# A change to a kernel

A Trainium2 kernel in raw Bass. Each change is traced through the code before it is run; then its result is given, and at the end why.

## The inputs

From the reference program:

~~~python
kernel_name = 'mk_recurrent_d1_jaxref_r8_4fe92c'
~~~

The reference program's inputs, by name, type and shape:

~~~text
L0_attn_x: float32 [8, 512, 128]
L0_attn_uv_w: float32 [128, 256]
L0_attn_o_w: float32 [128, 128]
L0_attn_rpe_pos_w: float32 [1, 32]
L0_attn_rpe_ln_w: float32 [3, 32]
L0_attn_rpe_ln_b: float32 [3, 32]
L0_attn_rpe_fc_w: float32 [3, 32, 32]
L0_attn_rpe_out_ln_w: float32 [32]
L0_attn_rpe_out_ln_b: float32 [32]
L0_attn_rpe_out_w: float32 [32, 128]
L0_ffn_W1: float32 [8, 128, 512]
L0_ffn_b1: float32 [8, 512]
L0_ffn_W2: float32 [8, 512, 128]
L0_ffn_b2: float32 [8, 128]
L0_ffn_Wr: float32 [128, 8]
L0_ffn_br: float32 [8]
L0_ffn_gamma: float32 [128]
L0_ffn_beta: float32 [128]
~~~

## The kernel

This version passes the check below. Parts that the changes do not touch are left out, as marked.

~~~python
from contextlib import ExitStack
import numpy as np
import concourse.bass as bass
from concourse import mybir
ALU = mybir.AluOpType
ACT = mybir.ActivationFunctionType
AX = mybir.AxisListType.X
F32 = mybir.dt.float32
F32R = mybir.dt.float32r
U32 = mybir.dt.uint32
P = 128
B, S, D = 8, 512, 128
E, F, TOPK = 8, 512, 2
R, L = 32, 3
NT = S // P
NC = S // 2 // P
KC = S // P
LC = S // P
FC = F // P
RG = P // R
PW = 2 * S // RG
GB = 4
HT = TOPK * FC
EPS = 1e-5
GAMMA = 0.99
LAYER_AT = [2, 5, 8, 10]
STEPS = 11
ROUTER_AT = B
VARIANCE_AT, ROOT_AT, LAGS_AT = 0, 2, 4
SPECTRUM_AT = [6, 7, 8, 9]
FORTH_AT = [11, 13, 15, 17, 30, 32, 34, 36]
BACK_AT = [20, 22, 24, 26, 39, 43, 47, 63]
YT_AT = [14, 18, 25, 33, 41, 49, 57]
S_AT = [23, 25, 28, 30, 42, 46, 54, 63]
TANH_AT = [20, 24, 30, 38, 45, 53, 61]
SPLIT_FROM = 5
DVE_JOBS = [
    ("w2", 0), ("eps", 3), ("spread", 3), ("layer", 3), ("w2", 1), ("products", 0), ("products", 1),
    ("w2", 2), ("sum", 0), ("products", 2), ("norm", 0),
    ("products", 3), ("sum", 1), ("split", 4), ("conv", 0), ("norm", 1), ("split", 5),
    ("result", 0), ("conv", 1), ("w2", 3), ("split", 6), ("conv", 2), ("result", 1), ("sum", 2),
    ("conv", 3), ("norm", 2), ("split", 7), ("result", 2), ("w2", 4),
    ("products", 4), ("products", 5), ("sum", 3), ("products", 6), ("norm", 3),
    ("products", 7), ("w2", 5), ("result", 3),
    ("h", 40), ("conv", 4), ("h", 41), ("sum", 4), ("h", 42), ("h", 43), ("norm", 4), ("h", 44),
    ("conv", 5), ("h", 45), ("w2", 6), ("h", 46), ("result", 4), ("h", 47), ("h", 48), ("conv", 6),
    ("h", 49), ("h", 50), ("sum", 5), ("h", 51), ("w2", 7), ("norm", 5), ("h", 52), ("h", 53), ("h", 54),
    ("result", 5), ("h", 55), ("h", 56), ("h", 57), ("h", 58), ("sum", 6), ("h", 59), ("norm", 6),
    ("h", 60), ("h", 61), ("h", 62), ("result", 6), ("h", 63),
    ("sum", 7), ("conv", 7), ("norm", 7), ("result", 7)]
POOL_JOBS = [
    ("w1", 0), ("layer", 3), ("w1", 1), ("cs", 0), ("w1", 2), ("fold", 4), ("fold", 5),
    ("spectrum", 0), ("spectrum", 1), ("root", 0), ("affine", 0),
    ("spectrum", 2), ("w1", 3), ("spectrum", 3), ("root", 1), ("affine", 1), ("fold", 6),
    ("w1", 4), ("fold", 7), ("root", 2), ("affine", 2),
    ("spectrum", 4), ("w1", 5), ("spectrum", 5), ("root", 3), ("spectrum", 6), ("affine", 3),
    ("spectrum", 7), ("w1", 6), ("root", 4), ("affine", 4), ("w1", 7), ("root", 5), ("affine", 5),
    ("root", 6), ("affine", 6), ("root", 7), ("affine", 7)]
STORES = [[], [], [], [0, 1], [2, 3], [4], [5], [6, 7]]
RELOADS = [[0, 1, 2, 3], [], [], [4, 5], [6, 7], [], [], []]
def shape_tables():
    k = (np.arange(S) + 0.5) * (2 * np.pi / (2 * S))
    n = S / 2 - 0.5 - np.arange(S // 2)
    cs = np.stack([np.cos(np.outer(n, k)), np.sin(np.outer(n, k))])
    fwd = cs.reshape(2, NC, P, S).transpose(2, 1, 0, 3)
    inv = cs.transpose(2, 0, 1).reshape(KC, P, 2, S // 2).transpose(1, 0, 2, 3)
    lag = np.arange(S)
    decay = GAMMA ** lag / S * np.where(lag == 0, 0.5, 1.0)
    al = np.stack([np.cos(np.outer(lag, k)), -np.sin(np.outer(lag, k))]) * decay[None, :, None]
    al = al.reshape(2, LC, P, S).transpose(2, 1, 0, 3)
    same = np.kron(np.eye(RG), np.ones((R, R)))
    sign = np.zeros((P, 4))
    for g, (even, odd) in enumerate([(0, 1), (2, 3), (0, 1), (2, 3)]):
        sign[g * R:(g + 1) * R, even] = 1
        sign[g * R:(g + 1) * R, odd] = 1 if g < 2 else -1
    c128 = np.concatenate([np.eye(P), same, sign], axis=1)
    rep = np.tile(np.eye(R), (1, RG))
    half = np.arange(PW)
    pos = np.stack([half, half + PW, -half, -half - PW])
    mask4 = np.kron(np.eye(RG), np.ones((1, R)))
    c4 = np.concatenate([pos, mask4], axis=1)
    c8 = np.concatenate([np.tile(np.arange(E), (B, 1)), np.eye(B), np.ones((B, P))], axis=1)
    f = np.float32
    c32 = np.zeros((R, P + PW + P))
    c32[:, 0:P] = rep
    c32[0:RG, P:] = c4
    wide = np.zeros((P, c128.shape[1] + c8.shape[1]))
    wide[:, 0:c128.shape[1]] = c128
    wide[0:B, c128.shape[1]:] = c8
    return {"fwd": fwd.reshape(P, -1).astype(f), "inv": inv.reshape(P, -1).astype(f),
            "lag": al.reshape(P, -1).astype(f), "c128": wide.astype(f), "c32": c32.astype(f)}
def build(nc, x, uv_w, o_w, pos_w, ln_w, ln_b, fc_w, out_ln_w, out_ln_b, out_w,
          W1, b1, W2, b2, Wr, br, gamma, beta, t_fwd, t_inv, t_lag, t_c128, t_c32, out):
    with ExitStack() as ctx:
        def sb(name, shape, dt=F32):
            return ctx.enter_context(nc.sbuf_tensor(name, shape, dt))
        def sem(name):
            return ctx.enter_context(nc.semaphore(name))
        NX = NR = 4
# ... lines 100 to 103 left out
        uT = sb("uT", [P, B, S])
        vt = sb("vt", [P, GB, 2, NC, D])
        pm = sb("pm", [P, 2, 2, NC, D])
        pm_hi = sb("pm_hi", [P, 2, NC, GB, D], F32R)
        pm_lo = sb("pm_lo", [P, 2, NC, GB, D], F32R)
        Y = sb("Y", [P, KC, 2, GB, D])
        prod = sb("prod", [P, 4, GB, D])
        A_sb = sb("A_sb", [P, KC, 2, D])
        cs_hi = sb("cs_hi", [P, NC, 2, S], F32R)
# ... lines 113 to 118 left out
        NH = 4
        h_ring = sb("h_ring", [P, NH, S])
        O_sb = sb("O_sb", [P, 2, S // 2])
        conv = sb("conv", [P, S])
        NY = 3
        yT = sb("yT", [P, NY, S])
# ... lines 125 to 161 left out
        minus_half = sb("minus_half", [P, 8])
        root = sb("root", [P, 8])
        layer_var = sb("layer_var", [P, 8])
        layer_r = sb("layer_r", [P, 8])
        def flat(t):
            return t.rearrange("p a b -> p (a b)")
        lag_sb = Y[:].rearrange("p a r b d -> p (a r b d)").rearrange("p (l r k) -> p l r k", l=LC, r=2)
        teto = prod[:, 0:2]
        cs_raw = inv_sb[:].rearrange("p a r i -> p (a r i)")
        uvw = O_sb[:].rearrange("p a i -> p (a i)")[:, 0:2 * D]
        b1_sb = conv[0:E, :]
        c32 = yT[:].rearrange("p a s -> p (a s)")[0:R, 0:P + PW + P]
        act, sq = flat(zb[:, 0])[:, 0:PW], flat(zb[:, 0])[:, PW:2 * PW]
# ... lines 175 to 194 left out
        bank = [ctx.enter_context(nc.psum_tensor(f"bank{n}", [P, 512], F32)) for n in range(8)]
        T_PS = bank[0:2] + bank[6:8]
        H_PS = bank[0:2]
        U_PS = OUT_PS = bank[2]
        V_PS = EO_PS = bank[3]
        R_PS = S_PS = bank[4]
        Q_PS = YT_PS = bank[5]
        RT_PS, PICK_PS = bank[0:2]
        A_PS = V_RI = bank[6:8]
# ... lines 204 to 215 left out
        xn_done = sem("xn_done")
        xT_ps, xhi_done, xrev_done, xlo_done = (
            sem("xT_ps"), sem("xhi_done"), sem("xrev_done"), sem("xlo_done"))
        uvw_split = sem("uvw_split")
        u_ps, v_ps, u_done, v_done = sem("u_ps"), sem("v_ps"), sem("u_done"), sem("v_done")
# ... lines 221 to 249 left out
        def bcast(ap, shape):
            return ap.broadcast_to(list(shape))
        @block.sync
        def _(sp):
            def load_x(n):
                if n >= NX and n < B:
                    sp.wait_ge(xn_done, n - NX + 1)
                sp.dma_start(x_ring[:, n % NX], x_v[n]).then_inc(x_in[n % NX], 16)
            def reload_x(b):
                if b >= NX:
                    sp.wait_ge(out_done[b % NX], 16)
                sp.dma_start(x_ring[:, b % NX], x_v[b]).then_inc(x_in[b % NX], 16)
            load_x(0)
            load_x(1)
            sp.dma_start(uvw, uv_w).then_inc(uvw_in, 16)
            for b in range(2, NX):
                load_x(b)
            for b in range(NX, B):
                load_x(b)
            for dst, src in ((wr_sb[:], Wr), (br8, br.partition_broadcast(B)),
                             (b1_sb, b1), (b2_sb[:], b2)):
                sp.dma_start(dst, src).then_inc(late_in, 16)
            sp.dma_start(cs_raw, t_fwd).then_inc(cs_in, 16)
            sp.dma_start(Y[:].rearrange("p a r b d -> p (a r b d)"), t_lag).then_inc(lag_in, 16)
            sp.wait_ge(idx_done, 1)
            chosen = {}
            def fetch_w1(b):
                if b >= 1:
                    sp.wait_ge(w1_split, TOPK * b)
                for j in range(TOPK):
                    chosen[b, j] = sp.value_load(idx[b:b + 1, j:j + 1], min_val=0, max_val=E - 1)
                    sp.dma_start(w1_raw[:, j, :], W1[bass.ds(chosen[b, j], 1), :, :]
                                 .rearrange("e d f -> d (e f)")).then_inc(w1_in, 16)
            def fetch_w2(b):
                if b >= 2:
                    sp.wait_ge(w2_mm, HT * (b - 1))
                for j in range(TOPK):
                    e = sp.value_load(idx[b:b + 1, j:j + 1], min_val=0, max_val=E - 1)
                    sp.dma_start(w2_s[:, b % 2, j], w2_v[bass.ds(e, 1), :, :, :]
                                 .rearrange("e p c d -> p (e c) d")).then_inc(w2_in[b % 2], 16)
            fetch_w1(0)
            fetch_w2(0)
            for dst, src in ((ow_sb[:], o_w), (gam[:], gamma.partition_broadcast(P)),
                             (bet[:], beta.partition_broadcast(P))):
                sp.dma_start(dst, src).then_inc(last_in, 16)
            sp.wait_ge(xn_done, B)
            for b in range(B):
                if b + 1 < B:
                    fetch_w1(b + 1)
                    fetch_w2(b + 1)
                for n in STORES[b]:
                    sp.wait_ge(res_done, n + 1)
                    sp.dma_start(out_v[n], x_ring[:, n % NX]).then_inc(out_done[n % NX], 16)
                for n in RELOADS[b]:
                    reload_x(n)
                if b == 0:
                    sp.wait_ge(cs_split, 1)
                    sp.dma_start(inv_sb[:].rearrange("p a r i -> p (a r i)"), t_inv).then_inc(inv_in, 16)
            for n in range(NX):
                sp.wait_ge(out_done[n], 16 * (B // NX))
        @block.scalar
        def _(act_e):
            for dst, src in ((c128[:], t_c128),):
                act_e.dma_start(dst, src).then_inc(consts_in, 16)
            for dst, src in ((c32, t_c32), (l0, pos_w.rearrange("a r -> (a r)").partition_broadcast(RG)),
                             (rows8[0:L], ln_w), (rows8[L:2 * L], ln_b),
                             (rows8[2 * L:2 * L + 1], out_ln_w.unsqueeze(0)),
                             (rows8[2 * L + 1:2 * L + 2], out_ln_b.unsqueeze(0)),
                             (fcow[:, 0:L * R].rearrange("f (l j) -> f l j", l=L),
                              fc_w.rearrange("l f j -> f l j")),
                             (fcow[:, L * R:L * R + D], out_w)):
                act_e.dma_start(dst, src).then_inc(rpe_in, 16)
            def xn_hi(b):
                act_e.wait_ge(xT_ps, b + 1)
                nc.scalar.activation(xT_hi[:, b, :], T_PS[b % NR][:], ACT.Copy,
                                     accum_out=xsum[:, b:b + 1]).then_inc(xhi_done, 1)
                if b >= NR:
                    act_e.wait_ge(v_ps, b - NR + 1)
                nc.scalar.activation(xR_hi[:, b % NR], T_PS[b % NR][:, S - 1:S // 2 - 1:-1],
                                     ACT.Copy).then_inc(xrev_done, 1)
            def layer_square(n):
                act_e.wait_ge(hc_ps, n + 1)
                nc.scalar.activation(sq, R_PS[:, 0:PW], ACT.Square).then_inc(sq_done, 1)
                nc.scalar.activation(hc, R_PS[:, 0:PW], ACT.Copy).then_inc(hc_done, 1)
            def layer_silu(n):
                scale, bias = (n, L + n) if n < L else (2 * L, 2 * L + 1)
                act_e.wait_ge(nrm_done, n + 1)
                nc.scalar.activation(act, nrm, ACT.Silu, bias=lnT[:, bias:bias + 1],
                                     scale=lnT[:, scale:scale + 1]).then_inc(act_done, 1)
            def router_exponentials():
                act_e.wait_ge(nmax_done, 1)
                nc.scalar.activation(ex[:], logit[:], ACT.Exp, bias=nmax,
                                     accum_out=esum).then_inc(exp_done, 1)
                act_e.wait_ge(gap_done, 1)
                nc.scalar.activation(e1, gap, ACT.Exp).then_inc(exp2_done, 1)
            def silu_uv(b):
                act_e.wait_ge(u_ps, b + 1)
                nc.scalar.activation(uT[:, b, :], U_PS[:], ACT.Silu).then_inc(u_done, 1)
                act_e.wait_ge(v_ps, b + 1)
                if b >= GB:
                    act_e.wait_ge(pm_done, b - GB + 1)
                nc.scalar.activation(vt[:, b % GB].rearrange("p r c d -> p (r c d)"), V_PS[:],
                                     ACT.Silu).then_inc(v_done, 1)
            for b in range(STEPS):
                if b - 1 in LAYER_AT:
                    layer_square(LAYER_AT.index(b - 1))
                if b == ROUTER_AT + 1:
                    router_exponentials()
                if 1 <= b <= B:
                    xn_hi(b - 1)
                if 3 <= b < B + 3:
                    silu_uv(b - 3)
                if b - 2 in LAYER_AT:
                    layer_silu(LAYER_AT.index(b - 2))
                if b == ROUTER_AT + 1:
                    act_e.wait_ge(cs_in, 16)
                    nc.scalar.activation(cs_hi[:].rearrange("p c r k -> p (c r k)"), cs_raw,
                                         ACT.Copy).then_inc(cs_hi_done, 1)
            def lag_rows():
                act_e.wait_ge(teto_ps, 1)
                for n in range(2):
                    nc.scalar.activation(teto[:, n].rearrange("p q d -> p (q d)"),
                                         A_PS[n][:], ACT.Copy).then_inc(teto_done, 1)
            def filter_read():
                act_e.wait_ge(A_ps, 1)
                for m in range(2):
                    nc.scalar.activation(A_sb[:, 2 * m:2 * m + 2].rearrange("p a r d -> p (a r d)"),
                                         A_PS[m][:], ACT.Copy).then_inc(A_done, 1)
            def w1_upper(b):
                act_e.wait_ge(w1_in, 16 * TOPK * (b + 1))
                if b == 1:
                    act_e.wait_ge(v_ps, B)
                if b >= 2:
                    act_e.wait_ge(h_ps, HT * (b - 1))
                for j in range(TOPK):
                    nc.scalar.activation(w1_hi[:, b % 2, j], w1_raw[:, j], ACT.Copy).then_inc(w1_hi_done, 1)
            def gelu(n):
                b, j, c = n // HT, n % HT // FC, n % FC
                act_e.wait_ge(h_ps, n + 1)
                if n >= NH:
                    act_e.wait_ge(w2_mm, n - NH + 1)
                nc.scalar.activation(h_ring[:, n % NH], H_PS[n % 2][:], ACT.Gelu,
                                     bias=b1_sel[:, c, j, b:b + 1]).then_inc(h_done, 1)
                if b >= SPLIT_FROM:
                    if n == HT * SPLIT_FROM:
                        act_e.wait_ge(vim_ps, KC * B // GB)
                    nc.scalar.activation(h_hi[:, n % NH], H_PS[n % 2][:], ACT.Gelu,
                                         bias=b1_sel[:, c, j, b:b + 1]).then_inc(h_hi_done, 1)
            def experts_out(b):
                act_e.wait_ge(w2_mm, HT * (b + 1))
                if b >= NY:
                    act_e.wait_ge(y_ps, b - NY + 1)
                nc.scalar.activation(yT[:, b % NY], OUT_PS[:], ACT.Identity,
                                     bias=b2_mix[:, b:b + 1]).then_inc(yT_done, 1)
            def odd_part(b):
                act_e.wait_ge(eo_ps, b + 1)
                if b >= 2:
                    act_e.wait_ge(eo_read, b - 1)
                nc.scalar.activation(O_sb[:, b % 2], EO_PS[:, S // 2:S], ACT.Copy).then_inc(O_done, 1)
            def gate_tanh(b):
                act_e.wait_ge(zg_done, b + 1)
                if b >= 2:
                    act_e.wait_ge(res_done, b - 1)
                nc.scalar.activation(th[:, b % 2], zb[:, b % 2], ACT.Tanh, scale=0.5).then_inc(th_done, 1)
            w1_upper(0)
            act_e.wait_ge(sel_done, 1)
            layer_square(L)
            for n in range(HT * B + 2):
                if n < HT * B:
                    gelu(n)
                    if n % HT == 0 and n // HT + 1 < B:
                        w1_upper(n // HT + 1)
                if n % HT == 1 and n >= HT:
                    experts_out(n // HT - 1)
                if n - 2 == ROOT_AT:
                    layer_silu(L)
# ... lines 426 to 435 left out
        def _(pool):
            steps = [0]
            def step(ins):
                steps[0] += 1
                ins.then_inc(pool_step, 1)
                pool.wait_ge(pool_step, steps[0])
            def inverse_root(out_r, var, n):
                step(nc.gpsimd.tensor_scalar(root[:, 0:n], var, EPS, None, ALU.add))
                return nc.gpsimd.tensor_tensor(out_r, root[:, 0:n], minus_half[:, 0:n], ALU.pow)
            def gate_root(b):
                pool.wait_ge(ystats_done, b + 1)
                pool.wait_ge(*((rstd_done, B) if b == 0 else (yrstd_done, b)))
                inverse_root(yrstd[:], ymv[:, :, 1], NT).then_inc(yrstd_done, 1)
            def layer_root(n):
                pool.wait_ge(varT_done, n + 1)
                if n >= 1:
                    pool.wait_ge(layer_r_done, n)
                nc.gpsimd.tensor_tensor(layer_r[:], layer_var[:], minus_half[:], ALU.pow).then_inc(
                    layer_r_done, 1)
            def rows_root(b):
                pool.wait_ge(stats_done, b + 1)
                if b >= 1:
                    pool.wait_ge(rstd_done, b)
                inverse_root(rstd[:, b], mv[:, b, :, 1], NT).then_inc(rstd_done, 1)
            def fold(b):
                pool.wait_ge(v_done, b + 1)
                if b >= 2:
                    pool.wait_ge(pm_split, b - 1)
                nc.gpsimd.tensor_tensor(pm[:, b % 2, 0], vt[:, b % GB, 0], vt[:, b % GB, 1], ALU.add)
                nc.gpsimd.tensor_tensor(pm[:, b % 2, 1], vt[:, b % GB, 0], vt[:, b % GB, 1],
                                        ALU.subtract).then_inc(pm_done, 1)
            def spectrum(q):
                pool.wait_ge(vim_read, q + 1)
                if q == KC:
                    pool.wait_ge(eo_ps, GB)
                nc.gpsimd.tensor_tensor(Y[:, q % KC, 0], prod[:, 0], prod[:, 2], ALU.subtract)
                nc.gpsimd.tensor_tensor(Y[:, q % KC, 1], prod[:, 1], prod[:, 3],
                                        ALU.add).then_inc(Y_done, 1)
            def w1_lower(b):
                for j in range(TOPK):
                    pool.wait_ge(w1_hi_done, TOPK * b + j + 1)
                    nc.gpsimd.tensor_tensor(w1_lo[:, b % 2, j], w1_raw[:, j], w1_hi[:, b % 2, j],
                                            ALU.subtract).then_inc(w1_split, 1)
            def gate_affine(b):
                if b == 0:
                    pool.wait_ge(last_in, 16 * 3)
                pool.wait_ge(z_done, b + 1)
                step(nc.gpsimd.tensor_tensor(zb[:, b % 2], zb[:, b % 2],
                                             bcast(gam[:].unsqueeze(1), [P, NT, D]), ALU.mult))
                nc.gpsimd.tensor_tensor(zb[:, b % 2], zb[:, b % 2],
                                        bcast(bet[:].unsqueeze(1), [P, NT, D]),
                                        ALU.add).then_inc(zg_done, 1)
            def cs_lower():
                pool.wait_ge(cs_hi_done, 1)
                nc.gpsimd.tensor_tensor(cs_lo[:].rearrange("p c r k -> p (c r k)"), cs_raw,
                                        cs_hi[:].rearrange("p c r k -> p (c r k)"),
                                        ALU.subtract).then_inc(cs_split, 1)
            step(nc.gpsimd.memset(minus_half[:], -0.5))
            for b in range(STEPS):
                if b < B:
                    rows_root(b)
                if 5 <= b < GB + 5:
                    fold(b - 5)
                if b - 1 in LAYER_AT:
                    layer_root(LAYER_AT.index(b - 1))
            jobs = {"w1": w1_lower, "layer": layer_root, "spectrum": spectrum, "fold": fold, "root": gate_root,
                    "affine": gate_affine}
            for what, n in POOL_JOBS:
                if what == "cs":
                    cs_lower()
                else:
                    jobs[what](n)
        @block.vector
        def _(dve):
            steps = [0]
            def step(ins):
                steps[0] += 1
                ins.then_inc(dve_step, 1)
                dve.wait_ge(dve_step, steps[0])
            def row_stats(src, st, out_mv):
                for t in range(NT):
                    last = nc.vector.bn_stats(st[:, t], src[:, t])
                step(last)
                for t in range(NT):
                    last = nc.vector.bn_aggr(out_mv[:, t], st[:, t])
                return last
            def x_stats(b):
                dve.wait_ge(x_in[b % NX], 16 * (b // NX + 1))
                if b >= 1:
                    dve.wait_ge(stats_done, b)
                row_stats(x_ring[:, b % NX], stats, mv[:, b]).then_inc(stats_done, 1)
            def normalize(b):
                dve.wait_ge(rstd_done, b + 1)
                if b >= 2:
                    dve.wait_ge(xT_ps, b - 1)
                for t in range(NT):
                    last = nc.vector.tensor_scalar(xn[:, b % 2, t], x_ring[:, b % NX, t],
                                                   mv[:, b, t, 0:1], rstd[:, b, t:t + 1],
                                                   ALU.subtract, ALU.mult)
                last.then_inc(xn_done, 1)
            def normalize_again(b):
                dve.wait_ge(x_in[b % NX], 16 * (B // NX + b // NX + 1))
                for t in range(NT):
                    last = nc.vector.tensor_scalar(yb[:, b % 2, t], x_ring[:, b % NX, t],
                                                   mv[:, b, t, 0:1], rstd[:, b, t:t + 1],
                                                   ALU.subtract, ALU.mult)
                last.then_inc(xn2_done, 1)
            def w2_scale(b):
                dve.wait_ge(w2_in[b % 2], 16 * TOPK * (b // 2 + 1))
                if b == 0:
                    dve.wait_ge(sel_done, 1)
                if b < SPLIT_FROM:
                    for j in range(TOPK):
                        last = nc.vector.tensor_scalar(w2_s[:, b % 2, j], w2_s[:, b % 2, j],
                                                       cw_all[:, j, b:b + 1], None, ALU.mult)
                else:
                    if b == SPLIT_FROM:
                        dve.wait_ge(vim_ps, KC * B // GB)
                    for j in range(TOPK):
                        last = nc.vector.tensor_scalar(w2_hi[:, b % 2, j], w2_s[:, b % 2, j],
# ... lines 556 to 562 left out
            def h_lower(n):
                dve.wait_ge(h_hi_done, n - HT * SPLIT_FROM + 1)
                if n == HT * SPLIT_FROM:
                    dve.wait_ge(vim_ps, KC * B // GB)
                nc.vector.tensor_tensor(h_lo[:, n % NH], h_ring[:, n % NH], h_hi[:, n % NH],
                                        ALU.subtract).then_inc(h_split, 1)
            def xn_lo(b):
                dve.wait_ge(xrev_done, b + 1)
                nc.vector.tensor_tensor(xT_lo[:, b, :], T_PS[b % NR][:], xT_hi[:, b, :],
                                        ALU.subtract)
                if b >= NR:
                    dve.wait_ge(v_ps, b - NR + 1)
                nc.vector.tensor_tensor(xR_lo[:, b % NR], T_PS[b % NR][:, S - 1:S // 2 - 1:-1],
                                        xR_hi[:, b % NR], ALU.subtract).then_inc(xlo_done, 1)
            def split_fold(b):
                dve.wait_ge(pm_done, b + 1)
                if b == GB:
                    dve.wait_ge(vim_ps, KC)
                step(nc.vector.tensor_copy(pm_hi[:, :, :, b % GB, :], pm[:, b % 2]))
                nc.vector.tensor_tensor(pm_lo[:, :, :, b % GB, :], pm[:, b % 2],
                                        pm_hi[:, :, :, b % GB, :], ALU.subtract).then_inc(pm_split, 1)
            def layer_eps(n):
                dve.wait_ge(var_ps, n + 1)
                nc.vector.tensor_scalar(layer_var[:], Q_PS[:, 0:8], EPS, None, ALU.add).then_inc(varT_done, 1)
            def layer_spread(n):
                dve.wait_ge(layer_r_done, n + 1)
                nc.vector.tensor_copy(root_b.rearrange("p (q j) -> p q j", j=R),
                                      bcast(layer_r[:].unsqueeze(2), [P, 8, R])).then_inc(root_b_done, 1)
            def layer_norm(n):
                dve.wait_ge(root_ps, n + 1)
                dve.wait_ge(hc_done, n + 1)
                nc.vector.tensor_tensor(nrm, Q_PS[:, PW:2 * PW], hc, ALU.mult).then_inc(nrm_done, 1)
            def position_weights():
                dve.wait_ge(rpe_in, 16 * 8)
                dve.wait_ge(consts_in, 16)
                nc.vector.tensor_copy(rows32.rearrange("r (g j) -> r g j", g=RG),
                                      bcast(rows8.unsqueeze(1), [8, RG, R]))
                step(nc.vector.tensor_reduce(lmean[:, 0:1], l0, AX, ALU.add))
                step(nc.vector.tensor_scalar(lmean[:, 1:2], lmean[:, 0:1], -1.0 / R, None, ALU.mult))
                step(nc.vector.tensor_scalar(l0c, l0, lmean[:, 1:2], None, ALU.add))
                nc.vector.tensor_tensor(L0.rearrange("r (g j) -> r g j", g=RG),
                                        bcast(l0c.unsqueeze(1), [RG, RG, R]),
                                        mask4.rearrange("r (g j) -> r g j", g=RG), ALU.mult)
                nc.vector.tensor_scalar(same32[:], same, 1.0 / R, None, ALU.mult).then_inc(rpe_ready, 1)
# ... lines 607 to 618 left out
            def router_mean():
                dve.wait_ge(xhi_done, B)
                nc.vector.tensor_scalar(xmean[:], xsum[:], 1.0 / S, None, ALU.mult).then_inc(xmean_done, 1)
            def router_logits():
                dve.wait_ge(logit_ps, 1)
                step(nc.vector.tensor_tensor(logit[:], RT_PS[0:B, 0:E], br8, ALU.add))
                step(nc.vector.tensor_reduce(rx[:, 0:1], logit[:], AX, ALU.max))
                nc.vector.tensor_scalar(nmax, rx[:, 0:1], -1.0, None, ALU.mult).then_inc(nmax_done, 1)
            def router_top():
                dve.wait_ge(exp_done, 1)
                step(nc.vector.reciprocal(rx[:, 3:4], esum))
                step(nc.vector.tensor_scalar(rw[:], ex[:], rx[:, 3:4], None, ALU.mult))
                step(nc.vector.max(top8[:], rw[:]))
                nc.vector.tensor_tensor(gap, top8[:, 1:2], top8[:, 0:1], ALU.subtract).then_inc(gap_done, 1)
                nc.vector.max_index(idx[:], top8[:], rw[:]).then_inc(idx_done, 1)
                dve.wait_ge(idx_done, 1)
                step(nc.vector.tensor_copy(idxf[:], idx[:]))
                for j in range(TOPK):
                    nc.vector.tensor_scalar(onehot[:, j], iota8, idxf[:, j:j + 1], None, ALU.is_equal)
            def router_mix():
                dve.wait_ge(exp2_done, 1)
                step(nc.vector.tensor_scalar(rx[:, 6:7], e1, 1.0, None, ALU.add))
                step(nc.vector.reciprocal(cw[:, 0:1], rx[:, 6:7]))
                step(nc.vector.tensor_tensor(cw[:, 1:2], e1, cw[:, 0:1], ALU.mult))
                for j in range(TOPK):
                    nc.vector.tensor_scalar(diag[:, j], ident8, cw[:, j:j + 1], None, ALU.mult)
                step(nc.vector.tensor_scalar(ex[:], onehot[:, 0], cw[:, 0:1], None, ALU.mult))
                nc.vector.scalar_tensor_tensor(out=onehot[:, 2], in0=onehot[:, 1], scalar=cw[:, 1:2],
                                               in1=ex[:], op0=ALU.mult, op1=ALU.add).then_inc(pick_done, 1)
            def router_picks():
                dve.wait_ge(pickT_ps, 1)
                nc.vector.tensor_copy(selT[:].rearrange("e q b -> e (q b)"),
                                      RT_PS[0:E, 64:64 + 3 * B]).then_inc(pickT_done, 1)
                dve.wait_ge(sel_ps, 1)
                n1 = FC * TOPK * B
                o = 64 + n1
                nc.vector.tensor_copy(b1_sel[:].rearrange("p c j b -> p (c j b)"), PICK_PS[:, 64:64 + n1])
                nc.vector.tensor_copy(b2_mix[:], PICK_PS[:, o:o + B])
                nc.vector.tensor_copy(cw_all[:].rearrange("p j b -> p (j b)"),
                                      PICK_PS[:, o + B:o + 3 * B]).then_inc(sel_done, 1)
            for b in range(STEPS):
                if b < B:
                    x_stats(b)
                if b == 1:
                    dve.wait_ge(uvw_in, 16)
                    step(nc.vector.tensor_copy(uvw_hi[:], uvw))
                    nc.vector.tensor_tensor(uvw_lo[:], uvw, uvw_hi[:], ALU.subtract).then_inc(uvw_split, 1)
                if 1 <= b <= B:
                    normalize(b - 1)
                if b - 2 in LAYER_AT:
                    layer_spread(LAYER_AT.index(b - 2))
                if b == ROUTER_AT + 1:
                    router_logits()
                if 2 <= b < B + 2:
                    xn_lo(b - 2)
                if b == LAYER_AT[0] - 1:
                    position_weights()
                if b == LAYER_AT[0]:
                    position_matrices()
                if b == ROUTER_AT:
                    router_mean()
                if b == ROUTER_AT + 1:
                    router_top()
                if b == ROUTER_AT + 2:
                    router_mix()
                    router_picks()
                if b - 2 in LAYER_AT:
                    layer_norm(LAYER_AT.index(b - 2))
                if 6 <= b < GB + 6:
                    split_fold(b - 6)
                if b - 1 in LAYER_AT:
                    layer_eps(LAYER_AT.index(b - 1))
            def products(q):
                kc = q % KC
                a_re = bcast(A_sb[:, kc, 0].unsqueeze(1), [P, GB, D])
                a_im = bcast(A_sb[:, kc, 1].unsqueeze(1), [P, GB, D])
                v_re = V_RI[0][:].rearrange("p (b d) -> p b d", b=GB)
                v_im = V_RI[1][:].rearrange("p (b d) -> p b d", b=GB)
                if q == 0:
                    dve.wait_ge(A_done, 2)
                if q >= 1:
                    dve.wait_ge(Y_done, q)
                dve.wait_ge(vre_ps, q + 1)
                nc.vector.tensor_tensor(prod[:, 0], v_re, a_re, ALU.mult)
                nc.vector.tensor_tensor(prod[:, 1], v_re, a_im, ALU.mult).then_inc(vre_read, 1)
                dve.wait_ge(vim_ps, q + 1)
                nc.vector.tensor_tensor(prod[:, 2], v_im, a_im, ALU.mult)
                nc.vector.tensor_tensor(prod[:, 3], v_im, a_re, ALU.mult).then_inc(vim_read, 1)
            def convolved(b):
                dve.wait_ge(O_done, b + 1)
                if b >= 1:
                    dve.wait_ge(conv_done, b)
                nc.vector.tensor_tensor(conv[:, 0:S // 2], EO_PS[:, 0:S // 2], O_sb[:, b % 2], ALU.add)
                nc.vector.tensor_tensor(conv[:, S - 1:S // 2 - 1:-1], EO_PS[:, 0:S // 2], O_sb[:, b % 2],
                                        ALU.subtract).then_inc(eo_read, 1)
                dve.wait_ge(eo_read, b + 1)
                nc.vector.tensor_tensor(uT[:, b, :], uT[:, b, :], conv[:], ALU.mult).then_inc(conv_done, 1)
            def gate_sum(b):
                normalize_again(b)
                dve.wait_ge(y_ps, b + 1)
                dve.wait_ge(xn2_done, b + 1)
                nc.vector.tensor_tensor(yb[:, b % 2].rearrange("p t d -> p (t d)"), YT_PS[:],
                                        yb[:, b % 2].rearrange("p t d -> p (t d)"),
                                        ALU.add).then_inc(y_read, 1)
                dve.wait_ge(y_read, b + 1)
                if b >= 1:
                    dve.wait_ge(z_done, b)
                row_stats(yb[:, b % 2], ystats, ymv).then_inc(ystats_done, 1)
            def gate_norm(b):
                dve.wait_ge(yrstd_done, b + 1)
                for t in range(NT):
                    last = nc.vector.tensor_scalar(zb[:, b % 2, t], yb[:, b % 2, t], ymv[:, t, 0:1],
                                                   yrstd[:, t:t + 1], ALU.subtract, ALU.mult)
                last.then_inc(z_done, 1)
            def result(b):
                w = th[:, b % 2]
                dve.wait_ge(th_done, b + 1)
                step(nc.vector.scalar_tensor_tensor(out=w, in0=w, scalar=1.0, in1=zb[:, b % 2],
                                                    op0=ALU.add, op1=ALU.mult))
                dve.wait_ge(s_ps, b + 1)
                nc.vector.tensor_tensor(w, S_PS[:].rearrange("p (t d) -> p t d", t=NT), w,
                                        ALU.mult).then_inc(s_read, 1)
                dve.wait_ge(s_read, b + 1)
                nc.vector.scalar_tensor_tensor(out=x_ring[:, b % NX], in0=w, scalar=0.5,
                                               in1=x_ring[:, b % NX], op0=ALU.mult,
                                               op1=ALU.add).then_inc(res_done, 1)
            jobs = {"w2": w2_scale, "eps": layer_eps, "spread": layer_spread, "layer": layer_norm,
                    "h": h_lower, "products": products, "conv": convolved, "split": split_fold,
                    "sum": gate_sum, "norm": gate_norm, "result": result}
            for what, n in DVE_JOBS:
                jobs[what](n)
        @block.tensor
        def _(pe):
            def three(out_ps, w_hi, w_lo, m_hi, m_lo, start=True, stop=True):
                nc.tensor.matmul(out_ps, w_hi, m_hi, start=start, stop=False)
                nc.tensor.matmul(out_ps, w_hi, m_lo, start=False, stop=False)
                return nc.tensor.matmul(out_ps, w_lo, m_hi, start=False, stop=stop)
            def transpose_x(b):
                pe.wait_ge(xn_done, b + 1)
                if b == 0:
                    pe.wait_ge(consts_in, 16)
                if b >= NR:
                    pe.wait_ge(xlo_done, b - NR + 1)
                for t in range(NT):
                    last = nc.tensor.transpose(T_PS[b % NR][:, t * P:(t + 1) * P], xn[:, b % 2, t], ident)
                last.then_inc(xT_ps, 1)
            def project(b):
                pe.wait_ge(xlo_done, b + 1)
                if b == 0:
                    pe.wait_ge(uvw_split, 1)
                if b >= 1:
                    pe.wait_ge(u_done, b)
                three(U_PS[:], uvw_hi[:, 0:D], uvw_lo[:, 0:D], xT_hi[:, b], xT_lo[:, b]).then_inc(u_ps, 1)
                if b >= 1:
                    pe.wait_ge(v_done, b)
                for r in range(2):
                    for c in range(NC):
                        rows = slice(c * P, (c + 1) * P)
                        hi, lo = (xT_hi[:, b, rows], xT_lo[:, b, rows]) if r == 0 else \
                            (xR_hi[:, b % NR, rows], xR_lo[:, b % NR, rows])
                        o = (r * NC + c) * D
                        last = three(V_PS[:, o:o + D], hi, lo,
                                     uvw_hi[:, D:2 * D], uvw_lo[:, D:2 * D])
                last.then_inc(v_ps, 1)
            def layer_product(n):
                if n == 0:
                    pe.wait_ge(rpe_ready, 2)
                    nc.tensor.matmul(R_PS[:, 0:PW], L0, pos, start=True, stop=True).then_inc(hc_ps, 1)
                else:
                    pe.wait_ge(act_done, n)
                    nc.tensor.matmul(R_PS[:, 0:PW], fc_bd[:, n - 1].rearrange("p g j -> p (g j)"), act,
                                     start=True, stop=True).then_inc(hc_ps, 1)
            def layer_variance(n):
                pe.wait_ge(sq_done, n + 1)
                for cc in range(2):
                    last = nc.tensor.matmul(Q_PS[:, cc * RG:(cc + 1) * RG], sq[:, cc * P:(cc + 1) * P],
                                            same32[:, 0:P:R], start=True, stop=True)
                last.then_inc(var_ps, 1)
            def layer_root_back(n):
                pe.wait_ge(root_b_done, n + 1)
                for cc in range(2):
                    last = nc.tensor.transpose(Q_PS[:, PW + cc * P:PW + (cc + 1) * P],
                                               root_b[:, cc * P:(cc + 1) * P], ident)
                last.then_inc(root_ps, 1)
            def even_odd_lags():
                pe.wait_ge(act_done, L + 1)
                for cc in range(2):
                    last = nc.tensor.matmul(A_PS[cc][:], act[:, cc * P:(cc + 1) * P],
                                            ow_v.rearrange("p q d -> p (q d)"), start=True, stop=True)
                last.then_inc(teto_ps, 1)
            def filter_spectrum(kc):
                if kc == 0:
                    pe.wait_ge(teto_done, 2)
                    pe.wait_ge(lag_in, 16)
                for ri in range(2):
                    o = (kc % 2) * 2 * D + ri * D
                    for lc in range(LC):
                        last = nc.tensor.matmul(A_PS[kc // 2][:, o:o + D],
                                                lag_sb[:, lc, ri, kc * P:(kc + 1) * P],
                                                teto[:, lc % 2, 2 * (lc // 2) + ri],
                                                start=(lc == 0), stop=(lc == LC - 1))
                if kc == KC - 1:
                    last.then_inc(A_ps, 1)
            def router_logits():
                pe.wait_ge(xmean_done, 1)
                pe.wait_ge(late_in, 16 * 4)
                pe.wait_ge(xlo_done, 6)
                nc.tensor.matmul(RT_PS[0:B, 0:E], xmean[:], wr_sb[:], start=True, stop=True).then_inc(logit_ps, 1)
            def router_picks():
                pe.wait_ge(pick_done, 1)
                for q in range(3):
                    last = nc.tensor.transpose(RT_PS[0:E, 64 + q * B:64 + (q + 1) * B], onehot[:, q], ident8)
                last.then_inc(pickT_ps, 1)
                pe.wait_ge(pickT_done, 1)
                picks = selT[:, 0:TOPK].rearrange("e j b -> e (j b)")
                w = TOPK * B
                for c in range(FC):
                    nc.tensor.matmul(PICK_PS[:, 64 + c * w:64 + (c + 1) * w], b1_sb[:, c * P:(c + 1) * P], picks,
                                     start=True, stop=True)
                o = 64 + FC * w
                nc.tensor.matmul(PICK_PS[:, o:o + B], b2_sb[:], selT[:, 2], start=True, stop=True)
                nc.tensor.matmul(PICK_PS[:, o + B:o + B + w], ones8, diag[:].rearrange("b j c -> b (j c)"),
                                 start=True, stop=True).then_inc(sel_ps, 1)
            for b in range(STEPS):
                if 1 <= b <= B:
                    transpose_x(b - 1)
                if b == LAYER_AT[0]:
                    pe.wait_ge(rpe_ready, 1)
                    nc.tensor.transpose(R_PS[:, 0:8], rows32, ident[0:8, 0:8])
                    nc.tensor.matmul(R_PS[:, P:P + L * R + D], rep, fcow, start=True,
                                     stop=True).then_inc(rpe_pe, 1)
                if b - 1 in LAYER_AT:
                    layer_variance(LAYER_AT.index(b - 1))
                if b - 2 in LAYER_AT:
                    layer_root_back(LAYER_AT.index(b - 2))
                if 3 <= b < B + 3:
                    project(b - 3)
                if b == ROUTER_AT:
                    router_logits()
                if b == ROUTER_AT + 2:
                    router_picks()
                if b in LAYER_AT:
                    layer_product(LAYER_AT.index(b))
            def hidden(n):
                b, j, c = n // HT, n % HT // FC, n % FC
                if n % FC == 0:
                    pe.wait_ge(w1_split, n // FC + 1)
                if n >= 2:
                    pe.wait_ge(h_done, n - 1)
                if n - 2 >= HT * SPLIT_FROM:
                    pe.wait_ge(h_hi_done, n - 1 - HT * SPLIT_FROM)
                col = slice(c * P, (c + 1) * P)
                three(H_PS[n % 2][:], w1_hi[:, b % 2, j, col], w1_lo[:, b % 2, j, col],
                      xT_hi[:, b], xT_lo[:, b]).then_inc(h_ps, 1)
            def expert_out(n):
                b, i = n // HT, n % HT
                if i == 0:
                    pe.wait_ge(w2_scaled, b + 1)
                    if b >= 1:
                        pe.wait_ge(yT_done, b)
                pe.wait_ge(h_done, n + 1)
                j, c = i // FC, i % FC
                if b < SPLIT_FROM:
                    nc.tensor.matmul(OUT_PS[:], w2_s[:, b % 2, j, c], h_ring[:, n % NH],
                                     start=(i == 0), stop=(i == HT - 1)).then_inc(w2_mm, 1)
                else:
                    pe.wait_ge(h_split, n - HT * SPLIT_FROM + 1)
                    three(OUT_PS[:], w2_hi[:, b % 2, j, c], w2_lo[:, b % 2, j, c],
                          h_hi[:, n % NH], h_lo[:, n % NH],
                          start=(i == 0), stop=(i == HT - 1)).then_inc(w2_mm, 1)
            def transform(q):
                kc = q % KC
# ... lines 891 to 893 left out
                if kc == 0:
                    pe.wait_ge(pm_split, GB * (q // KC + 1))
                for ri, (done, read) in enumerate(((vre_ps, vre_read), (vim_ps, vim_read))):
                    if q >= 1:
                        pe.wait_ge(read, q)
# ... lines 899 to 905 left out
            def transform_back(b):
                pe.wait_ge(Y_done, KC * (b // GB + 1))
                if b == 0:
                    pe.wait_ge(inv_in, 16)
                if b >= 1:
                    pe.wait_ge(eo_read, b)
                for ri in range(2):
                    for kc in range(KC):
                        last = nc.tensor.matmul(EO_PS[:, ri * S // 2:(ri + 1) * S // 2],
                                                Y[:, kc, ri, b % GB], inv_sb[:, kc, ri],
                                                start=(kc == 0), stop=(kc == KC - 1))
                last.then_inc(eo_ps, 1)
            def transpose_y(b):
                pe.wait_ge(yT_done, b + 1)
                if b >= 1:
                    pe.wait_ge(y_read, b)
                for t in range(NT):
                    last = nc.tensor.transpose(YT_PS[:, t * P:(t + 1) * P],
                                               yT[:, b % NY, t * P:(t + 1) * P], ident)
                last.then_inc(y_ps, 1)
            def mixed(b):
                pe.wait_ge(conv_done, b + 1)
                if b == 0:
                    pe.wait_ge(last_in, 16 * 3)
                if b >= 1:
                    pe.wait_ge(s_read, b)
                for t in range(NT):
                    last = nc.tensor.matmul(S_PS[:, t * P:(t + 1) * P], uT[:, b, t * P:(t + 1) * P],
                                            ow_sb[:], start=True, stop=True)
                last.then_inc(s_ps, 1)
# ... lines 936 to 938 left out
            hidden(1)
            for n in range(HT * B):
                if n + 2 < HT * B:
                    hidden(n + 2)
                expert_out(n)
# ... lines 944 to 955 left out
                if n in YT_AT:
                    transpose_y(YT_AT.index(n))
                if n in S_AT and n < HT * B - 1:
                    mixed(S_AT.index(n))
            transpose_y(B - 1)
            mixed(B - 1)
NAMES = ["L0_attn_x", "L0_attn_uv_w", "L0_attn_o_w", "L0_attn_rpe_pos_w", "L0_attn_rpe_ln_w",
# ... lines 963 to 965 left out
def kernel(**inputs):
    import concourse.bacc as bacc
    from concourse.bass_utils import run_bass_kernel_spmd
    nc = bacc.Bacc("TRN2", target_bir_lowering=False, num_devices=1)
    arrays = {f"in_{n}": np.ascontiguousarray(inputs[n]) for n in NAMES}
    arrays.update({f"table_{n}": a for n, a in shape_tables().items()})
    args = [nc.dram_tensor(n, a.shape, mybir.dt.from_np(a.dtype), kind="ExternalInput").ap()
            for n, a in arrays.items()]
    args.append(nc.dram_tensor("out_0_dram", (B, S, D), F32, kind="ExternalOutput").ap())
    build(nc, *args)
    r = run_bass_kernel_spmd(nc, [arrays], core_ids=[0])
    return r.results[0]["out_0_dram"]
~~~

## The check

Each version is built for the chip and then run in the instruction-level simulator with its race detector on. The run must end, and the outputs must be finite and agree with the reference within bounds. A version can fail by a data race, a semaphore race, a deadlock, NaN or inf, wrong values, a read of memory that it has not written, or a refusal by the build. The simulator fills memory that was never written with NaN and refuses most reads of bytes that still belong to an earlier tile.

## Change 1, to the kernel above

~~~diff
--- before.py
+++ after.py
@@ -23,8 +23,8 @@
 HT = TOPK * FC
 EPS = 1e-5
 GAMMA = 0.99
-LAYER_AT = [2, 5, 8, 10]
-STEPS = 11
+LAYER_AT = [4, 7, 10, 12]
+STEPS = B + 5
 ROUTER_AT = B
 VARIANCE_AT, ROOT_AT, LAGS_AT = 0, 2, 4
 SPECTRUM_AT = [6, 7, 8, 9]
@@ -34,28 +34,26 @@
 S_AT = [23, 25, 28, 30, 42, 46, 54, 63]
 TANH_AT = [20, 24, 30, 38, 45, 53, 61]
 SPLIT_FROM = 5
-DVE_JOBS = [
-    ("w2", 0), ("eps", 3), ("spread", 3), ("layer", 3), ("w2", 1), ("products", 0), ("products", 1),
-    ("w2", 2), ("sum", 0), ("products", 2), ("norm", 0),
-    ("products", 3), ("sum", 1), ("split", 4), ("conv", 0), ("norm", 1), ("split", 5),
-    ("result", 0), ("conv", 1), ("w2", 3), ("split", 6), ("conv", 2), ("result", 1), ("sum", 2),
-    ("conv", 3), ("norm", 2), ("split", 7), ("result", 2), ("w2", 4),
-    ("products", 4), ("products", 5), ("sum", 3), ("products", 6), ("norm", 3),
-    ("products", 7), ("w2", 5), ("result", 3),
-    ("h", 40), ("conv", 4), ("h", 41), ("sum", 4), ("h", 42), ("h", 43), ("norm", 4), ("h", 44),
-    ("conv", 5), ("h", 45), ("w2", 6), ("h", 46), ("result", 4), ("h", 47), ("h", 48), ("conv", 6),
-    ("h", 49), ("h", 50), ("sum", 5), ("h", 51), ("w2", 7), ("norm", 5), ("h", 52), ("h", 53), ("h", 54),
-    ("result", 5), ("h", 55), ("h", 56), ("h", 57), ("h", 58), ("sum", 6), ("h", 59), ("norm", 6),
-    ("h", 60), ("h", 61), ("h", 62), ("result", 6), ("h", 63),
-    ("sum", 7), ("conv", 7), ("norm", 7), ("result", 7)]
-POOL_JOBS = [
-    ("w1", 0), ("layer", 3), ("w1", 1), ("cs", 0), ("w1", 2), ("fold", 4), ("fold", 5),
-    ("spectrum", 0), ("spectrum", 1), ("root", 0), ("affine", 0),
-    ("spectrum", 2), ("w1", 3), ("spectrum", 3), ("root", 1), ("affine", 1), ("fold", 6),
-    ("w1", 4), ("fold", 7), ("root", 2), ("affine", 2),
-    ("spectrum", 4), ("w1", 5), ("spectrum", 5), ("root", 3), ("spectrum", 6), ("affine", 3),
-    ("spectrum", 7), ("w1", 6), ("root", 4), ("affine", 4), ("w1", 7), ("root", 5), ("affine", 5),
-    ("root", 6), ("affine", 6), ("root", 7), ("affine", 7)]
+def in_order(at):
+    return [job for _, job in sorted((tile, (kind, first + n)) for (kind, first), tiles in at.items()
+                                     for n, tile in enumerate(tiles))]
+DVE_JOBS = in_order({
+    ("w2", 0): [-1, 3, 11, 19, 28, 35, 44, 52],
+    ("eps", L): [0.5], ("spread", L): [1], ("layer", L): [2],
+    ("split", 2): [0, 0.1, 18.5, 19.2, 20.5, 22.5],
+    ("products", 0): [11.1, 13, 15, 17, 30, 32, 34, 36],
+    ("conv", 0): [21, 23, 25, 27, 40, 44, 48, 65],
+    ("sum", 0): [14.5, 18, 25.5, 33.5, 41.5, 49.5, 57.5, 64.5],
+    ("norm", 0): [15.6, 19.5, 26.5, 34.5, 42.3, 50.3, 58.3, 66],
+    ("result", 0): [22, 25.8, 30.2, 38, 45.5, 55, 62.5, 70],
+    ("h", HT * SPLIT_FROM): [n - 0.8 for n in range(HT * SPLIT_FROM, HT * B)]})
+POOL_JOBS = in_order({
+    ("w1", 0): [-2, 1.5, 8, 16, 24, 32, 40, 48],
+    ("cs", 0): [-1], ("layer", L): [0.5],
+    ("fold", 4): [1.6, 1.7, 19.4, 20],
+    ("spectrum", 0): [11, 13, 15, 17.5, 30, 32, 34, 36.5],
+    ("root", 0): [14.8, 18.2, 25.6, 33.1, 41, 49, 57, 64],
+    ("affine", 0): [15.7, 19.2, 26.6, 34.6, 42, 50, 58, 65]})
 STORES = [[], [], [], [0, 1], [2, 3], [4], [5], [6, 7]]
 RELOADS = [[0, 1, 2, 3], [], [], [4, 5], [6, 7], [], [], []]
 def shape_tables():
@@ -289,13 +287,16 @@
                                  .rearrange("e p c d -> p (e c) d")).then_inc(w2_in[b % 2], 16)
             fetch_w1(0)
             fetch_w2(0)
+            fetch_w1(1)
+            fetch_w2(1)
             for dst, src in ((ow_sb[:], o_w), (gam[:], gamma.partition_broadcast(P)),
                              (bet[:], beta.partition_broadcast(P))):
                 sp.dma_start(dst, src).then_inc(last_in, 16)
             sp.wait_ge(xn_done, B)
             for b in range(B):
-                if b + 1 < B:
-                    fetch_w1(b + 1)
+                if b + 2 < B:
+                    fetch_w1(b + 2)
+                if 1 <= b < B - 1:
                     fetch_w2(b + 1)
                 for n in STORES[b]:
                     sp.wait_ge(res_done, n + 1)
@@ -323,6 +324,7 @@
                 act_e.wait_ge(xT_ps, b + 1)
                 nc.scalar.activation(xT_hi[:, b, :], T_PS[b % NR][:], ACT.Copy,
                                      accum_out=xsum[:, b:b + 1]).then_inc(xhi_done, 1)
+            def xn_hi_reversed(b):
                 if b >= NR:
                     act_e.wait_ge(v_ps, b - NR + 1)
                 nc.scalar.activation(xR_hi[:, b % NR], T_PS[b % NR][:, S - 1:S // 2 - 1:-1],
@@ -351,17 +353,19 @@
                 nc.scalar.activation(vt[:, b % GB].rearrange("p r c d -> p (r c d)"), V_PS[:],
                                      ACT.Silu).then_inc(v_done, 1)
             for b in range(STEPS):
+                if 1 <= b <= B:
+                    xn_hi(b - 1)
                 if b - 1 in LAYER_AT:
                     layer_square(LAYER_AT.index(b - 1))
+                if 4 <= b < B + 4:
+                    xn_hi_reversed(b - 4)
                 if b == ROUTER_AT + 1:
                     router_exponentials()
-                if 1 <= b <= B:
-                    xn_hi(b - 1)
-                if 3 <= b < B + 3:
-                    silu_uv(b - 3)
+                if 5 <= b < B + 5:
+                    silu_uv(b - 5)
                 if b - 2 in LAYER_AT:
                     layer_silu(LAYER_AT.index(b - 2))
-                if b == ROUTER_AT + 1:
+                if b == STEPS - 3:
                     act_e.wait_ge(cs_in, 16)
                     nc.scalar.activation(cs_hi[:].rearrange("p c r k -> p (c r k)"), cs_raw,
                                          ACT.Copy).then_inc(cs_hi_done, 1)
@@ -494,8 +498,8 @@
             for b in range(STEPS):
                 if b < B:
                     rows_root(b)
-                if 5 <= b < GB + 5:
-                    fold(b - 5)
+                if 6 <= b < GB + 6:
+                    fold(b - 6)
                 if b - 1 in LAYER_AT:
                     layer_root(LAYER_AT.index(b - 1))
             jobs = {"w1": w1_lower, "layer": layer_root, "spectrum": spectrum, "fold": fold, "root": gate_root,
@@ -669,8 +673,8 @@
                     layer_spread(LAYER_AT.index(b - 2))
                 if b == ROUTER_AT + 1:
                     router_logits()
-                if 2 <= b < B + 2:
-                    xn_lo(b - 2)
+                if 4 <= b < B + 4:
+                    xn_lo(b - 4)
                 if b == LAYER_AT[0] - 1:
                     position_weights()
                 if b == LAYER_AT[0]:
@@ -684,8 +688,8 @@
                     router_picks()
                 if b - 2 in LAYER_AT:
                     layer_norm(LAYER_AT.index(b - 2))
-                if 6 <= b < GB + 6:
-                    split_fold(b - 6)
+                if 7 <= b < 9:
+                    split_fold(b - 7)
                 if b - 1 in LAYER_AT:
                     layer_eps(LAYER_AT.index(b - 1))
             def products(q):
@@ -822,10 +826,11 @@
             def router_logits():
                 pe.wait_ge(xmean_done, 1)
                 pe.wait_ge(late_in, 16 * 4)
-                pe.wait_ge(xlo_done, 6)
+                pe.wait_ge(xlo_done, B - NR + 1)
                 nc.tensor.matmul(RT_PS[0:B, 0:E], xmean[:], wr_sb[:], start=True, stop=True).then_inc(logit_ps, 1)
             def router_picks():
                 pe.wait_ge(pick_done, 1)
+                pe.wait_ge(xlo_done, B - NR + 2)
                 for q in range(3):
                     last = nc.tensor.transpose(RT_PS[0:E, 64 + q * B:64 + (q + 1) * B], onehot[:, q], ident8)
                 last.then_inc(pickT_ps, 1)
@@ -851,8 +856,8 @@
                     layer_variance(LAYER_AT.index(b - 1))
                 if b - 2 in LAYER_AT:
                     layer_root_back(LAYER_AT.index(b - 2))
-                if 3 <= b < B + 3:
-                    project(b - 3)
+                if 5 <= b < B + 5:
+                    project(b - 5)
                 if b == ROUTER_AT:
                     router_logits()
                 if b == ROUTER_AT + 2:
~~~

### Trace

1. Hunks in order.
 - `LAYER_AT`, `STEPS`: layer steps move to 4, 7, 10, 12, and the prologue gets 13 trips.
 - `DVE_JOBS`, `POOL_JOBS`: rebuilt by `in_order`; splits 2 and 3 become jobs.
 - SP: `fetch_w1(1)` and `fetch_w2(1)` move ahead of the `last_in` loads, and later W1 fetches run two ahead.
 - ACT: `xn_hi` is split (`xhi_done`, `xrev_done`), reversed copy at b-4, `silu_uv` at b-5, `cs_hi` at step 10.
 - Pool: `fold` at b-6. DVE: `xn_lo` at b-4, `split_fold(0..1)` at 7 and 8.
 - PE: router waits become `xlo_done` 5 and 6; `project` at b-5.

2. Constants. B, L, HT and SPLIT_FROM are defined before use. `in_order` sorts `(tile, (kind, n))`, so ties go by kind. The DVE list covers w2 0..7, split 2..7, products, conv, sum, norm and result 0..7, and h 40..63. Pool covers w1 0..7, folds 4..7, spectra, roots and affines 0..7. Nothing is lost or doubled.

3. Can the T_PS ring deadlock with `xn_lo` four steps back? `transpose_x(4)` at b=5 waits `xlo_done` 1, given by `xn_lo(0)` on DVE at b=4, which waits `xrev_done` 1 from ACT at b=4. `transpose_x(7)` at b=8 waits 4, given at DVE b=7. `normalize(7)` waits `xT_ps` 6, from PE b=6, which needs `xlo_done` 2 from b=5. `xn_hi_reversed(4)` at b=8 waits `v_ps` 1, from `project(0)` at PE b=5. All point backwards.

4. Can a bank be overwritten while ACT still reads it? `xn_lo(b)` waits `xrev_done` b+1, which follows both ACT reads of `T_PS[b % NR]` on ACT's strict FIFO, and the next transpose into that bank waits `xlo_done`. The Trainium skill's PSUM page says two engines on one bank and quadrant collide; this chain keeps them apart.

5. Router banks. `RT_PS` is bank 0, whose last transposed reader is `xn_lo(4)`: `xlo_done` 5, equal to `B - NR + 1`. `PICK_PS` is bank 1, last read by `xn_lo(5)`: 6, equal to the new second wait. Does waiting for 5 at PE b=8 lock? DVE b=8 runs `xn_lo(4)` before `router_mean`; ACT b=8 runs `xn_hi(7)`, `layer_square(1)`, then the reversed copy. `layer_square(1)` needs `hc_ps` 2 from PE b=7. No loop. At b=9 DVE does logits, `xn_lo(5)`, `router_top`; ACT does the reversed copy (needs `v_ps` 2, from PE b=6) before the exponentials. It proceeds.

6. Layer chain. n=0: product PE b=4 (`rpe_ready` 2 from DVE b=3 and 4), square ACT 5, eps DVE 5, root Pool 5, spread DVE 6, transpose PE 6, norm DVE 6, silu ACT 6, product 1 at PE 7. n=2: product 10, square 11, silu 12, product 3 at PE b=12 with `act_done` 3. `layer_square(L)` then follows the loop as its own line says. `position_matrices` is left out, but its place after the weights is kept.

7. V path. `fold(2)` at Pool b=8 waits `pm_split` 1, from DVE b=7; `fold(3)` waits 2, from DVE b=8. `silu_uv(7)` at b=12 waits `pm_done` 4, from Pool b=9. Splits 2 and 3 come after `w2(0)`, before `fold(4)`, which waits `pm_split` 3 before reusing pm slot 0. `transform(0)` waits `pm_split` 4. These close.

8. SP order. `fetch_w1(1)` waits `w1_split` 2: `w1_upper(0)` on ACT after its prologue and Pool's first job. Nothing there needs `last_in`. `fetch_w1(2)` waits 4: Pool's `w1(1)` follows `cs` and `layer 3`, with `eps 3` on DVE after splits 2 and 3. `w1_upper(1)` at n=0 needs `w1_in` 64 and `v_ps` 8. Reloads 0..3 now come after this and are first needed by `sum 0`. The one W1 buffer is refilled only after the Pool reads; `w1_in` is awaited at full totals of 32 per batch element.

9. Is `w2(2)` before `products(0)` a trap? It needs `fetch_w2(2)`: `w1_split` 6 and `w2_mm` 8. `w1_lower(2)` needs `w1_upper(2)` at ACT n=8, behind `gelu(8)` with `w2_mm` 5. PE reaches that without any product, because the first transform is planned at n=11. It closes.

10. Middle of the job lists. Pool `affine 1` waits `norm 1`, at 19.5 on DVE, before `split 6`, which waits `fold 6`; `split 5` uses `fold 5`, done early. `result 0` at 22 needs `mixed(0)` at PE n=23; PE gets there on `conv 0`, `w2_scaled` 3 and `w1_split` 7, without conv 1. `products(4)` now precedes `result 2`, while `mixed(3)` at n=30 waits `s_read` 3. The `mixed` call is printed last in the trip, after the left-out calls, and `transform(4)` is due at n=30 too, so products 4 can finish first.

11. `w2(5)` now precedes `products(7)` and waits `vim_ps` 8. `transform(7)` at n=36 waits only reads up to 7, from `products(6)` at 34, and experts to n=36 need `w2_scaled` 5. `products(7)` then needs `Y_done` 7 from spectrum 6. No cycle.

12. Tail. `h 55` precedes `result 5`, while `mixed(6)` at n=54 waits `s_read` 6: `hidden(55)` was issued at n=53, so h 55 can finish. `w2(7)` follows h 52; expert 7 starts at n=56. `h 63` needs `hidden(63)` at n=61 and `w2_mm` 60, and result 6 follows. `sum 7`, `conv 7`, `norm 7`, `result 7` match the closing `transpose_y` and `mixed`.

13. Buffer reuse under the new order. `zb` slot 0: result 0 at 22 before norm 2 at 26.5; slot 1: result 5 at 55 before norm 7. `yb` and `ymv`: each norm(b) precedes sum(b+1), which waits `z_done`. SBUF totals do not change. The aliases in left-out lines cannot be judged.

14. Weighing. No printed line gives a failing path. The riskiest new access is the router's write into banks 0 and 1 while the later transposes are still being read; `pe.wait_ge(xlo_done, B - NR + 2)` covers the second bank, and the count matches. A pass is forecast, with left-out aliases as the remaining doubt.

Verdict before the run: it passes the check (chance of passing: 85 in 100).

### Result

The version passed the check.

## Why change 1 passed

A near version deadlocked:

~~~text
DeadlockException: Deadlock detected!
simulate(): machine quiescent with 19 timeline(s) still parked — deadlock:
  core 0 I-1051: parked on SemWait { wait: SyncWait { sync_type: semaphore, id: 143, ant_name: Some("varT_done"), wait_mode: sem_ge_imm, wait_value: Some(3), wait_reg: None }, receive_overhead_ns: 8 }
  core 0 I-1410: parked on SemWait { wait: SyncWait { sync_type: semaphore, id: 126, ant_name: Some("xrev_done"), wait_mode: sem_ge_imm, wait_value: Some(6), wait_reg: None }, receive_overhead_ns: 7 }
[cut]
~~~

From that version to this one:

~~~diff
--- before.py
+++ after.py
@@ -44,8 +44,8 @@
     ("products", 0): [11.1, 13, 15, 17, 30, 32, 34, 36],
     ("conv", 0): [21, 23, 25, 27, 40, 44, 48, 65],
-    ("sum", 0): [14.5, 18, 25.5, 33, 41, 49, 57, 64],
+    ("sum", 0): [14.5, 18, 25.5, 33.5, 41.5, 49.5, 57.5, 64.5],
     ("norm", 0): [15.6, 19.5, 26.5, 34.5, 42.3, 50.3, 58.3, 66],
     ("result", 0): [22, 25.8, 30.2, 38, 45.5, 55, 62.5, 70],
-    ("h", HT * SPLIT_FROM): [n + 1.2 for n in range(HT * SPLIT_FROM, HT * B)]})
+    ("h", HT * SPLIT_FROM): [n - 0.8 for n in range(HT * SPLIT_FROM, HT * B)]})
 POOL_JOBS = in_order({
     ("w1", 0): [-2, 1.5, 8, 16, 24, 32, 40, 48],
@@ -358,8 +358,8 @@
                 if b - 1 in LAYER_AT:
                     layer_square(LAYER_AT.index(b - 1))
+                if 4 <= b < B + 4:
+                    xn_hi_reversed(b - 4)
                 if b == ROUTER_AT + 1:
                     router_exponentials()
-                if 4 <= b < B + 4:
-                    xn_hi_reversed(b - 4)
                 if 5 <= b < B + 5:
                     silu_uv(b - 5)
~~~

The tightest place is trip b = 9 on ACT and DVE. DVE runs `router_logits`, then `xn_lo(5)`, which waits `xrev_done` 6, and then `router_top`, which raises `gap_done`. ACT runs `xn_hi_reversed(5)`, which raises `xrev_done` to 6, and then `router_exponentials`, which waits for `gap_done`. With the reversed copy first, its only cross-engine needs are `xT_ps` (through the earlier `xn_hi`) and `v_ps` 2, raised by `project(1)` in trip 6, so both engines go on.

The near version has the two ACT calls the other way round. ACT then waits for `gap_done`, which DVE raises only after `xn_lo(5)`, and that waits for the copy queued behind ACT's own wait. I-1410, parked on `xrev_done` 6, fits `xn_lo(5)` exactly. I-1051, on `varT_done` 3, is `layer_root(2)` on Pool, starved because DVE never reaches `layer_eps(2)`. ACT's own park falls in the cut part, so that half is likely rather than printed.

The rule comes from the code: each engine's printed queue blocks on its waits in order. The original kernel had exponentials first too, but its `xn_lo(7)` at b = 9 needed `xrev_done` 8, already raised by `xn_hi(7)` in trip 8. Whether the job-list edits alone would lock was not run.

On a chip. No chip run of this version is shown, and a pass in the simulator leaves that open.

The trace in hindsight. The forecast was right. Step 5 decided it: "ACT does the reversed copy (needs `v_ps` 2, from PE b=6) before the exponentials", against DVE's `xn_lo(5)` ahead of `router_top`. That is the very order the near version lacked. Steps 9 to 11 lean on the left-out call sites of `transform` and on `w2_scale`, and step 6 on `position_matrices`; the simulator pass settles those for this version. Step 14 names the router's bank writes as riskiest, while the near run shows the ACT order of step 5 was the tight place.

To carry over. When a software pipeline's stages are delayed by different trips, list, for the one trip where a two-way exchange between engines occurs, the order of waits and increments on both queues, and check that no increment sits behind a wait that needs it.
